# Graph network layers with edge scatter, gated node updates and normalization

A Trainium2 kernel in raw Bass, and a series of changes to it. Each change is traced through the code, then its result is given.

The kernel sorts edge records into blocks, builds node tables in DRAM and runs several message passes over tiles of 128 edges, followed by dense layers over pairs of 128-node blocks. The sync and Pool queues load tables and gather rows into an eight-slot ring; the tensor engine forms one-hot, transposed and dense products in eight PSUM banks; the scalar engine copies and activates them; the vector engine builds one-hots, adds and keeps the statistics. Node features stay in `x_sb`, per-block sums in `acc`, and `hq` and `staged_x` carry one half per block of a pair. Ordering between the engines is by hand-counted semaphores, many of them raised at the start by the number of free slots, so that the first turns pass their slot waits.

## The inputs

The reference program's inputs, by name, type and shape:

~~~text
x: float32 [6250, 256]
src: int32 [106250]
dst: int32 [106250]
edge_weight: float32 [106250]
L0_gnn_W6: float32 [256, 256]
L0_gnn_b6: float32 [256]
L0_gnn_W7: float32 [256, 256]
L0_gnn_b7: float32 [256]
L0_gnn_Wp: float32 [256, 256]
L0_gnn_bp: float32 [256]
L1_gnn_w1: float32 [256, 128]
L1_gnn_b1: float32 [128]
L1_gnn_w2: float32 [128, 256]
L1_gnn_b2: float32 [256]
L1_gnn_gcn_w: float32 [256, 1]
L1_gnn_gcn_b: float32 [1]
L2_gnn_W1: float32 [256, 512]
L2_gnn_b1: float32 [256]
L2_gnn_W2: float32 [256, 256]
L2_gnn_b2: float32 [256]
L2_gnn_w_ih: float32 [768, 256]
L2_gnn_w_hh: float32 [768, 256]
L2_gnn_b_ih: float32 [768]
L2_gnn_b_hh: float32 [768]
L2_gnn_gamma: float32 [256]
L2_gnn_beta: float32 [256]
L3_gnn_W_f: float32 [128, 256]
L3_gnn_W_b: float32 [128, 256]
L3_gnn_bias_param: float32 [256]
~~~

## The kernel

This version passes the check below. Parts that the changes do not touch are left out, as marked.

~~~python
from contextlib import ExitStack
import concourse.bass as bass
from concourse import mybir
ALU = mybir.AluOpType
ACT = mybir.ActivationFunctionType
AX_X = mybir.AxisListType.X
F32 = mybir.dt.float32
BF16 = mybir.dt.bfloat16
I32 = mybir.dt.int32
I16 = mybir.dt.int16
ds = bass.ds
P = 128
D = 256
GROUP = 4
RING = 8
SPAN = 24
CHUNK = 16
WORDS = 4
def apart(engine, sem):
    engine.sem_inc(sem, 1)
class Chain:
    def __init__(self, engine, sem):
        self.engine, self.sem, self.count, self.start = engine, sem, 0, None
    def link(self, instruction):
        instruction.then_inc(self.sem, 1)
        self.count += 1
        base = 0 if self.start is None else self.start
        self.engine.wait_ge(self.sem, base + self.count)
    def enter(self, turn, per_turn):
        self.before, self.per_turn = self.count, per_turn
        self.start, self.count = turn * per_turn + self.before, 0
    def leave(self, turns):
        assert self.count == self.per_turn, (self.count, self.per_turn)
        self.start, self.count = None, self.before + turns * self.per_turn
def build(nc, A, out):
    N, _ = A["x"].shape
    E = A["src"].shape[0]
    NB = -(-N // P)
    NBE = NB + NB % 2
    PAIRS = NBE // 2
    LAST = N - (NB - 1) * P
    J = -(-E // (P * SPAN)) * SPAN
    FULL = E // J
    TAIL = E - FULL * J
    T_MAX = (E + NB * (P - 1 + CHUNK - 1)) // P
    T = -(-T_MAX // SPAN) * SPAN
    TURNS = T // SPAN
    TG = -(-T // P)
    TC = TG * P
    GROUPS = SPAN // GROUP
    NROW = P * J // CHUNK
    ROW_PAD = NROW - P // CHUNK - 1
    assert ROW_PAD * CHUNK >= E and TAIL > 1
    rec_d = nc.dram_tensor("records_by_dst", [P * J, WORDS], F32).ap()
    rec_s = nc.dram_tensor("records_by_src", [P * J, WORDS], F32).ap()
    wt_dram = nc.dram_tensor("weights_transposed", [2, P, 2560], F32).ap()
    h6_dram = nc.dram_tensor("h6_table", [NBE * P, D], F32).ap()
    q_dram = nc.dram_tensor("q_table", [NBE * P, D], F32).ap()
    x2_dram = nc.dram_tensor("x2_table", [NBE * P, D], F32).ap()
    fwd_dram = nc.dram_tensor("fwd_table", [NBE * P, P], F32).ap()
    bwd_dram = nc.dram_tensor("bwd_table", [NBE * P, P], F32).ap()
    ctx = ExitStack()
    with ctx:
        def sb(name, shape, dt=F32):
            return ctx.enter_context(nc.sbuf_tensor(name, shape, dt))
        def sem(name):
            return ctx.enter_context(nc.semaphore(name))
        bank = [ctx.enter_context(nc.psum_tensor(f"bank{i}", [P, 512], F32)) for i in range(8)]
        NX = NBE * D
# ... lines 70 to 96 left out
        def part(n, dt=F32):
            a = big[:, at[0]:at[0] + n]
            at[0] += n
            return a if dt == F32 else a.bitcast(dt)
# ... lines 101 to 135 left out
        sm_i = {n: sb(n, [P, NB + 1], I32) for n in ("ti_a", "ti_b")}
        row_b, blk_c, ge_sum = sb("row_b", [P, TG]), sb("blk_c", [P, TG]), sb("ge_sum", [P, TG])
        win_i_d, win_i_s = sb("win_i_d", [P, TG, 8], I32), sb("win_i_s", [P, TG, 8], I32)
        table3 = sb("table3", [P, 3, NB + 1], BF16)
        viol, flag_i = sb("viol", [P, 1]), sb("flag_i", [P, 1], I32)
        stats, mv_one, mv = sb("stats", [P, 2, 6]), sb("mv_one", [P, 2, 2]), sb("mv", [P, NBE, 2])
        cols = sb("cols", [P, 16])
        gw_bc, gate_bc, bias_bc = sb("gw_bc", [P, D]), sb("gate_bc", [P, D]), sb("bias_bc", [P, D])
        junk = sb("junk", [P, 4, 64])
        rz = oh[:, 0:8, :].rearrange("p r n -> p (r n)").rearrange("p (q n) -> p q n", q=2)
        n_sb = oh[:, 8:12, :].rearrange("p r n -> p (r n)").rearrange("p (q n) -> p q n", q=2)
        cnt_c = sb("cnt_c", [P, 2, 2])
        names = """consts pads_set edges_in weights_in wt_turned wt_copied wt_stored dve_chain pe_chain waited pool_waited
        act_chain totals_ready prefix_done flag_sum flag_ready win_d_ready win_s_ready records_ready
        diag_ready blk_bcast slow_pos pos_s_ready scat_staged rec_d_done win_d_in
        win_s_in win_turned win_copied arrays_ready deg_oh deg_mm deg_done
        comb_v comb_t comb_c comb_s comb_done seg_oh seg_mm seg_cp seg_ready
        sg_oh sg_t sg_cp sg_mm sg_sel sg_ready l0_ready staged one_hot mm accd
        d_staged d_t d_at d_m d_h d_m2 d_h7 d_res x_in var_ready rstd_ready wb_in consts_in
# ... lines 155 to 158 left out
        S = {n: sem(n) for n in names}
# ... lines 160 to 163 left out
        W_OFF = {"W1": 0, "W2": 512, "ih": 768, "hh": 1536, "F": 2304, "B": 2432}
        NAT = {"W1": (0, 2, 512), "W2": (1024, 2, 256), "ih": (1536, 6, 256), "hh": (3072, 6, 256),
               "F": (4608, 1, 256), "B": (4864, 1, 256)}
        TURN = []
# ... lines 168 to 173 left out
        def dense_rows(dram, block_no):
            return dram[ds(block_no * P, P), :]
        @block.sync
        def _(sp):
# ... lines 178 to 180 left out
            CUT = FULL // 16 * 16
# ... lines 182 to 205 left out
            sp.wait_ge(S["scat_staged"], 2 * (J // RING + 1))
            sp.dma_start(x_sb[:, 0:NB - 1, :], A["x"][0:(NB - 1) * P, :].rearrange("(b p) f -> p b f", p=P)).then_inc(S["x_in"], 16)
            sp.dma_start(x_sb[0:LAST, NB - 1, :], A["x"][(NB - 1) * P:N, :]).then_inc(S["x_in"], 16)
            def store_h6(i, q):
                sp.wait_ge(S["d_h"], i * 2 + q + 1 + 2)
                sp.dma_start(dense_rows(h6_dram, i * 2 + q), hq[:, q, :]).then_inc(pair["h_out"][q], 16)
            with sp.Fori(0, PAIRS) as i:
                for q in range(2):
# ... lines 214 to 225 left out
            sp.wait_ge(S["x2_done"], 1)
            sp.dma_start(x2_dram.rearrange("(b p) f -> p b f", p=P), x_sb).then_inc(S["p_loaded"], 16)
            sp.wait_ge(S["p_loaded"], 16)
            def load_pair(i):
                for q in range(2):
                    sp.wait_ge(S["d_t"], i * 2 + q + 1 + 2 * NBE)
                    sp.dma_start(staged_x[:, q, :], dense_rows(x2_dram, i * 2 + q)).then_inc(pair["p_in"][q], 16)
            def store_q(i):
                for q in range(2):
                    sp.wait_ge(S["d_h"], i * 2 + q + 3 + NBE)
                    sp.dma_start(dense_rows(q_dram, i * 2 + q), hq[:, q, :]).then_inc(pair["tab_out"][q], 16)
            load_pair(0)
            with sp.Fori(1, PAIRS) as i:
# ... lines 239 to 243 left out
            sp.dma_start(whh, wt_dram[:, :, 1536:2304].rearrange("k p n -> p k n")).then_inc(S["w5_in"], 16)
            sp.dma_start(w2t, wt_dram[:, :, 512:768].rearrange("k p n -> p k n")).then_inc(S["w5_in"], 16)
            for t, n in ((b2_bc, "L2_gnn_b2"), (gamma_bc, "L2_gnn_gamma"), (beta_bc, "L2_gnn_beta")):
                sp.dma_start(t, A[n].partition_broadcast(P)).then_inc(S["w5_in"], 16)
# ... lines 248 to 250 left out
            with sp.Fori(0, PAIRS) as i:
                for q in range(2):
                    sp.wait_ge(S["g_xn"], i * 2 + q + 1)
                    sp.dma_start(hq[:, q, :], dense_rows(x2_dram, i * 2 + q)).then_inc(pair["x2_in"][q], 16)
            sp.wait_ge(S["g_xn"], NBE + 2)
            with sp.Fori(0, PAIRS) as i:
                for q in range(2):
                    sp.wait_ge(S["f_res"], i * 2 + q + 1)
                    sp.dma_start(hq[:, q, :], dense_rows(x2_dram, i * 2 + q)).then_inc(pair["x2b_in"][q], 16)
            sp.wait_ge(S["f_res"], NBE + 2)
            with sp.Fori(0, PAIRS) as i:
                for q in range(2):
                    n = i * 2 + q
                    sp.wait_ge(S["d_h"], n + 3 + 2 * NBE)
                    sp.dma_start(dense_rows(fwd_dram, n), hq[:, q, 0:P]).then_inc(pair["tab_out"][q], 16)
                    sp.dma_start(dense_rows(bwd_dram, n), hq[:, q, P:D]).then_inc(pair["tab_out"][q], 16)
            sp.wait_ge(S["final_ready"], 1)
            with sp.Fori(0, PAIRS) as i:
                for q in range(2):
                    n = i * 2 + q
                    sp.wait_ge(S["f_out"], n + 1)
                    sp.dma_start(hq[:, q, 0:P], dense_rows(fwd_dram, n)).then_inc(pair["fin_in"][q], 16)
                    sp.dma_start(hq[:, q, P:D], dense_rows(bwd_dram, n)).then_inc(pair["fin_in"][q], 16)
            with sp.Fori(0, PAIRS - 1) as i:
                for q in range(2):
# ... lines 276 to 282 left out
        def _(pool):
# ... lines 284 to 295 left out
            def windows(rec, index, win, done):
                rows = rec.rearrange("(r s) w -> r (s w)", s=CHUNK)
                flat = win.rearrange("p g s w -> p g (s w)")
                for g in range(TG):
                    for k in range(P // CHUNK):
                        w = CHUNK * WORDS
                        pool.indirect_dma_start(out=flat[:, g, k * w:(k + 1) * w], out_offset=None, in_=rows,
                                                in_offset=bass.IndirectOffsetOnAxis(ap=index[:, g, k:k + 1], axis=0)).then_inc(done, 16)
            pool.wait_ge(S["flag_ready"], 1)
            unsorted = pool.value_load(flag_i[0:1, 0:1], min_val=0, max_val=E)
            with pool.If(unsorted > 0):
                pool.wait_ge(S["slow_pos"], 1)
                with pool.Fori(0, J) as j:
                    pool.wait_ge(S["rec_d_done"], j * 16)
                    pool.tensor_copy(stage_i[:, 0, 0:1], pos_d[:, ds(j, 1)]).then_inc(S["slow_pos"], 1)
                    pool.tensor_copy(stage_r[:, 0, 0, :], pay[:, ds(j, 1), :].rearrange("p a w -> p (a w)")).then_inc(S["slow_pos"], 1)
                    pool.wait_ge(S["slow_pos"], j * 2 + 3)
                    apart(pool, S["pool_waited"])
                    pool.indirect_dma_start(out=rec_d, out_offset=bass.IndirectOffsetOnAxis(ap=stage_i[:, 0, 0:1], axis=0),
                                            in_=stage_r[:, 0, 0, :], in_offset=None).then_inc(S["rec_d_done"], 16)
                pool.wait_ge(S["rec_d_done"], J * 16)
            with pool.Else():
                pool.dma_start(rec_d.rearrange("(p j) w -> p (j w)", j=J), pay[:, 0:J, :].rearrange("p j w -> p (j w)")).then_inc(S["rec_d_done"], 16)
                pool.wait_ge(S["rec_d_done"], 16)
            pool.wait_ge(S["win_d_ready"], 1)
            windows(rec_d, win_i_d, win_d, S["win_d_in"])
            def stage_scatter(first, v):
                pool.tensor_copy(stage_i[:, v, :], pos_s[:, ds(first, RING)]).then_inc(S["scat_staged"], 1)
                pool.tensor_copy(stage_r[:, v, :, :], pay[:, ds(first, RING), :]).then_inc(S["scat_staged"], 1)
            def scatter_turn(i, first):
                for v in range(3):
                    pool.wait_ge(S["scat_staged"], i * 6 + 2 * v + 2)
# ... lines 328 to 347 left out
            def gathers(k, table, width, index, free, base, together=1):
                def stage(first, v):
                    pool.tensor_copy(stage_i[:, v, :], index[:, ds(first, RING)]).then_inc(S["staged"], 1)
                rounds = (T // RING + 1) * k
                if k:
                    pool.wait_ge(S["staged"], rounds)
                stage(0, 0)
                with pool.Fori(0, TURNS) as i:
                    for u in range(SPAN):
# ... lines 357 to 361 left out
                        pool.indirect_dma_start(out=gbuf[:, u % RING, 0:width], out_offset=None, in_=table,
                                                in_offset=bass.IndirectOffsetOnAxis(ap=stage_i[:, v, u % RING:u % RING + 1], axis=0)).then_inc(gd[u % RING], 16)
                        if u % RING == RING // 2 - 1:
                            stage(i * SPAN + RING * (v + 1), (v + 1) % 3)
# ... lines 366 to 379 left out
        def _(pe):
            regs = [pe.alloc_register(f"pe_blk{j}") for j in range(8)]
            pe.sem_inc(S["mm"], 8)
            pe.sem_inc(S["seg_mm"], 4)
            pe.sem_inc(S["deg_mm"], 4)
            pe.sem_inc(S["sg_t"], 2)
            pe.sem_inc(S["sg_mm"], 2)
            pe.sem_inc(S["d_t"], 2)
            pe.sem_inc(S["d_m"], 2)
            pe.sem_inc(S["d_m2"], 2)
            pe.sem_inc(S["l2_p"], 4)
            pe.sem_inc(S["l2_c"], 12)
            for n in ("g_t1", "g_m", "g_t2", "g_ab"):
                pe.sem_inc(S[n], 2)
            pe.wait_ge(S["consts"], 9)
            pe.wait_ge(S["weights_in"], 16 * len(NAT))
            for m, (a, _, _) in enumerate(TURN):
                if m >= 4:
                    pe.wait_ge(S["wt_copied"], m - 3)
                pe.transpose(bank[4 + m % 4][:, 0:P], w_nat[:, a:a + P], ident[:, :]).then_inc(S["wt_turned"], 1)
            pe.wait_ge(S["totals_ready"], 1)
            for k, tot in enumerate((sm["tot_d"], sm["tot_s"])):
                pe.matmul(bank[k][:, 0:NB], before[:, :], tot[:, 0:NB], start=True, stop=True)
                pe.matmul(bank[k][:, 64:64 + NB], ones[:, :], tot[:, 0:NB], start=True, stop=True)
            pe.matmul(bank[1][:, 128:129], ones[:, :], viol[:, :], start=True, stop=True).then_inc(S["prefix_done"], 1)
            for k in range(2):
                for g in range(TG):
                    pe.wait_ge(S["diag_ready"], k * TG + g + 1)
                    pe.matmul(bank[2 + g // 4][:, g % 4 * P:(g % 4 + 1) * P], ones[:, :], diag[:, g % 2, :],
                              start=True, stop=True).then_inc(S["blk_bcast"], 1)
            def turn_windows(win, words, done, fills):
                pe.wait_ge(done, 16 * TG * (P // CHUNK))
# ... lines 412 to 421 left out
            def segment_sums(k):
                pe.wait_ge(S["seg_ready"], k + 1)
                with pe.Fori(0, T // 8) as i:
                    for u in range(8):
                        n = i * 8 + T * k + u
                        if u % 4 == 0:
                            pe.wait_ge(S["seg_cp"], i * 2 + T // 4 * k + u // 4 + 1)
                        pe.wait_ge(S["seg_oh"], n + 1)
                        pe.matmul(bank[2 + u // 4][:, u % 4 * 4:u % 4 * 4 + 4], ohb[:, u % 4, :],
                                  parts[:, ds(i * 8 + u, 1), :].rearrange("p a w -> p (a w)"), start=True, stop=True).then_inc(S["seg_mm"], 1)
            def combine(k, turns):
                for g in range(TG):
                    pe.wait_ge(S["comb_v"], k + 1)
                    mm = pe.transpose(bank[4 + g // 4][:, g % 4 * P:(g % 4 + 1) * P], val_b[:, g * P:(g + 1) * P], ident[:, :])
                    if g in (3, TG - 1):
                        mm.then_inc(S["comb_t"], 1)
                pe.wait_ge(S["comb_c"], 2 * k + 2)
                for g in range(TG):
                    mm = pe.matmul(bank[1][:, 0:NB], val_a[:, g * P:(g + 1) * P], tile_oh[:, g, :], start=(g == 0), stop=(g == TG - 1))
                mm.then_inc(S["comb_done"], 1)
# ... lines 442 to 475 left out
            def scatter_pass(k, kk, width):
                with pe.Fori(0, TURNS) as i:
                    for u in range(SPAN):
                        n = i * SPAN + T * kk + u
                        pe.wait_ge(S["one_hot"], n + 1)
                        pe.wait_ge(gd[u % RING], i * 48 + 16 * (T // RING * k + u // RING + 1))
                        pe.wait_ge(S["accd"], n + 1)
                        pe.matmul(bank[u % 4][:, 0:width], oh[:, u % 4, :], gbuf[:, u % RING, 0:width],
                                  start=True, stop=True).then_inc(S["mm"], 1)
            def turn(n, q, src, b):
                for k in range(2):
                    mm = pe.transpose(bank[b][:, k * P:(k + 1) * P], src[:, k * P:(k + 1) * P], ident[:, :])
                mm.then_inc(S["d_t"], 1)
# ... lines 489 to 506 left out
            with pe.Fori(0, PAIRS) as i:
# ... lines 508 to 521 left out
                for q in range(2):
# ... lines 523 to 525 left out
                    for k in range(2):
                        pe.matmul(bank[2 + q][:, 0:D], h7t[:, q, k * P:(k + 1) * P], w1[:, k, :], start=(k == 0), stop=False)
                    pe.matmul(bank[2 + q][:, 0:D], ones[0:1, :], bias_rows[0:1, D:2 * D], start=False, stop=True).then_inc(S["d_m2"], 1)
            pe.matmul(bank[0][0:1, 256:256 + D], ones[:, 0:1], zeros[:, :], start=True, stop=False, skip_group_check=True)
            with pe.Fori(0, NBE) as b:
                pe.wait_ge(S["col_ready"], b + 1)
                pe.matmul(bank[0][0:1, 256:256 + D], ones[:, 0:1], x_sb[:, ds(b, 1), :].rearrange("p a f -> p (a f)"),
                          start=False, stop=False, skip_group_check=True).then_inc(S["col_done"], 1)
            pe.wait_ge(S["wb_in"], 32 + 64)
            pe.wait_ge(S["gate_step"], 1)
# ... lines 536 to 543 left out
            pe.matmul(bank[1][0:1, 128:128 + D], cols[:, 6:7], wbuf[:, 256:512], start=True, stop=False)
            pe.matmul(bank[1][0:1, 128:128 + D], ones[0:1, 0:1], bias_rows[0:1, 0:D], start=False, stop=True).then_inc(S["pe_chain"], 1)
            pe.wait_ge(S["gate_step"], 4)
            pe.matmul(bank[4][:, 0:D], ones[0:1, :], staged_x[0:1, 1, :], start=True, stop=True).then_inc(S["pe_chain"], 1)
            node_values(2)
            segment_sums(1)
# ... lines 550 to 552 left out
            with pe.Fori(0, PAIRS) as i:
# ... lines 554 to 558 left out
                for q in range(2):
                    n = i * 2 + q
                    pe.wait_ge(S["d_at"], n + 1 + 2 + 2 * NBE)
                    pe.wait_ge(S["d_h"], n + 1 + NBE)
                    pe.wait_ge(S["p_split"], n + 1)
                    for k in range(2):
                        pe.matmul(bank[2 + q][:, 0:D], turned[:, q, k * P:(k + 1) * P], w_ab[:, k, D:2 * D], start=(k == 0), stop=(k == 1))
                    for k in range(2):
                        pe.matmul(bank[6 + q][:, 0:D], turned[:, q, k * P:(k + 1) * P], w_ab[:, k, 0:D], start=(k == 0), stop=False)
                    pe.matmul(bank[6 + q][:, 0:D], ones[0:1, :], bias_rows[0:1, D:2 * D], start=False, stop=True).then_inc(S["d_m"], 1)
            pe.wait_ge(S["pass_ready"], 1)
            with pe.Fori(0, TURNS) as i:
                for g in range(GROUPS + 2):
# ... lines 572 to 575 left out
                        for u in range(GROUP):
                            mm = pe.transpose(bank[g % 2][:, u * P:(u + 1) * P], oh[:, (4 * g + u) % 12, :], ident[:, :])
                        mm.then_inc(S["l2_t"], 1)
                    if 1 <= g <= GROUPS:
                        h = g - 1
                        if h % 2 == 0:
                            pe.load(regs, blk_s[0:1, ds(i * SPAN + 4 * h, 8)])
                        pe.wait_ge(S["l2_cp"], m - 1 + 1 + 2)
                        for u in range(GROUP):
                            b = pe.snap(regs[4 * (h % 2) + u], min_val=0, max_val=NB - 1)
                            if u % 2 == 0:
                                pe.wait_ge(S["l2_add"], i * (SPAN // 2) + 2 * h + u // 2 + 3)
                            for s in range(3):
                                mm = pe.matmul(bank[2 + u // 2][:, u % 2 * D:(u % 2 + 1) * D], oht[:, h % 2, u * P:(u + 1) * P],
                                               p3[:, s, ds(b, 1), :].rearrange("p a f -> p (a f)"), start=(s == 0), stop=(s == 2))
                            if u % 2:
                                mm.then_inc(S["l2_p"], 1)
                    if g >= 2:
                        h = g - 2
                        for u in range(GROUP):
                            t = 4 * h + u
                            n = i * SPAN + t
                            pe.wait_ge(S["l2_silu"], i * (SPAN // 2) + t // 2 + 1)
                            pe.wait_ge(S["l2_acc"], n + 1)
                            pe.matmul(bank[4 + u][:, 0:D + 1], oh[:, t % 12, :], msg[:, t % RING, :], start=True, stop=True).then_inc(S["l2_c"], 1)
            pe.wait_ge(S["w5_in"], 16 * 9)
            with pe.Fori(0, PAIRS) as i:
                for q in range(2):
                    n = i * 2 + q
                    pe.wait_ge(S["g_agg"], n + 1)
                    pe.wait_ge(S["g_a1"], n + 1)
                    pe.wait_ge(S["g_ag2"], n + 1)
                    for k in range(2):
                        mm = pe.transpose(bank[q][:, k * P:(k + 1) * P], staged_x[:, q, k * P:(k + 1) * P], ident[:, :])
                    mm.then_inc(S["g_t1"], 1)
                for q in range(2):
                    n = i * 2 + q
                    pe.wait_ge(S["g_a1"], n + 1 + 2)
                    for k in range(2):
                        mm = pe.matmul(bank[q][:, D:2 * D], h7t[:, q, k * P:(k + 1) * P], w2t[:, k, :], start=(k == 0), stop=(k == 1))
                    mm.then_inc(S["g_m"], 1)
                for q in range(2):
                    n = i * 2 + q
                    b = bank[2] if q == 0 else bank[7]
                    pe.wait_ge(S["g_ag2"], n + 1 + 2)
                    pe.wait_ge(pair["x2_in"][q], i * 16 + 16)
                    pe.wait_ge(S["g_a2"], n + 1)
                    for k in range(2):
                        pe.transpose(b[:, k * P:(k + 1) * P], tmp_q[:, q, k * P:(k + 1) * P], ident[:, :])
# ... lines 625 to 627 left out
                for q in range(2):
# ... lines 629 to 640 left out
                    for k in range(2):
                        pe.matmul(B_b[:, D:2 * D], turned[:, q, (2 + k) * P:(3 + k) * P], whh[:, k, 2 * D:3 * D], start=(k == 0), stop=False)
                    pe.matmul(B_b[:, D:2 * D], ones[0:1, :], gru_bias[:, 5 * D:6 * D], start=False, stop=True).then_inc(S["g_ab"], 1)
            with pe.Fori(0, PAIRS) as i:
                for q in range(2):
# ... lines 646 to 649 left out
                for q in range(2):
                    n = i * 2 + q
                    pe.wait_ge(S["d_at"], n + 1 + 2 + 3 * NBE)
                    pe.wait_ge(S["d_h"], n + 1 + 2 * NBE)
                    for k in range(2):
                        mm = pe.matmul(bank[6 + q][:, 0:D], turned[:, q, k * P:(k + 1) * P], w0[:, k, :], start=(k == 0), stop=(k == 1))
# ... lines 656 to 659 left out
        def _(act):
            for n in ("seg_cp", "sg_cp", "d_at", "d_h", "d_h7", "l2_cp", "g_a1", "g_a2", "g_tanh"):
                act.sem_inc(S[n], 2)
            for m, (_, k, o) in enumerate(TURN):
                act.wait_ge(S["wt_turned"], m + 1)
                act.activation(w_tr[:, k, o:o + P], bank[4 + m % 4][:, 0:P], ACT.Copy).then_inc(S["wt_copied"], 1)
            def copy_windows(dests, fills):
                for dst in dests:
                    for lo in range(0, TG, 4):
                        n = min(4, TG - lo) * P
                        act.wait_ge(S["win_turned"], fills + 1)
                        act.activation(dst[:, lo * P:lo * P + n], bank[4 + fills % 4][:, 0:n], ACT.Copy).then_inc(S["wt_copied"], 1)
                        fills += 1
                return fills
            def copy_sums(k):
                with act.Fori(0, T // 8) as i:
                    for h in range(2):
                        act.wait_ge(S["seg_mm"], i * 8 + T * k + 4 * h + 4 + 4)
                        act.activation(tile_sums[:, ds(i * 8 + 4 * h, 4), :].rearrange("p t w -> p (t w)"),
                                       bank[2 + h][:, 0:16], ACT.Copy).then_inc(S["seg_cp"], 1)
            def copy_combine(k):
                for h in range(2):
                    n = (4 if h == 0 else TG - 4) * P
                    act.wait_ge(S["comb_t"], 2 * k + h + 1)
                    act.activation(val_a[:, h * 4 * P:h * 4 * P + n], bank[4 + h][:, 0:n], ACT.Copy).then_inc(S["comb_c"], 1)
            def copy_turned(k):
                with act.Fori(0, TURNS) as i:
                    for g in range(GROUPS):
                        m = i * GROUPS + T // GROUP * k + g
                        act.wait_ge(S["sg_t"], m + 1 + 2)
                        act.wait_ge(S["sg_mm"], m + 1)
                        act.activation(oht[:, g % 2, :], bank[2 + g % 2][:, 0:256].bitcast(BF16), ACT.Copy).then_inc(S["sg_cp"], 1)
            sqrts = [0]
            def square_root(x):
                sqrts[0] += 1
                act.wait_ge(S["sqrt_in"], sqrts[0])
                act.activation(x, x, ACT.Sqrt).then_inc(S["sqrt_out"], 1)
# ... lines 697 to 704 left out
            def copy_block(n, q):
                act.wait_ge(S["d_t"], n + 1 + 2)
                act.wait_ge(S["d_m"], n + 1)
                act.activation(turned[:, q, 0:D], bank[4 + q][:, 0:D], ACT.Copy).then_inc(S["d_at"], 1)
            def d1(i, first):
                for q in range(2):
                    copy_block(i * 2 + q, q)
                for q in range(2):
                    act.wait_ge(S["d_m"], i * 2 + q + 1 + 2)
                    if not first:
                        act.wait_ge(pair["h_out"][q], i * 16)
                    act.activation(hq[:, q, :], bank[6 + q][:, 0:D], ACT.Relu).then_inc(S["d_h"], 1)
            d1(0, True)
            with act.Fori(1, PAIRS) as i:
                d1(i, False)
            with act.Fori(0, PAIRS) as i:
                for q in range(2):
                    copy_block(i * 2 + q + NBE, q)
                for q in range(2):
# ... lines 724 to 726 left out
                    act.activation(h7t[:, q, 0:P], bank[6 + q][:, 0:P], ACT.Relu, bias=cols[:, 0:1])
                    act.activation(h7t[:, q, P:D], bank[6 + q][:, P:D], ACT.Relu, bias=cols[:, 1:2]).then_inc(S["d_h7"], 1)
            square_root(sm["rstd"][:, 0:NBE])
            square_root(sm["t_a"][:, 0:NBE])
            act.wait_ge(S["gate_step"], 1)
            act.wait_ge(S["pe_chain"], 1)
            act.activation(cols[:, 4:6], bank[1][:, 0:2], ACT.Copy).then_inc(S["gate_step"], 1)
            act.wait_ge(S["pe_chain"], 2)
            act.activation(cols[:, 6:7], bank[1][:, 4:5], ACT.Relu, bias=cols[:, 2:3]).then_inc(S["gate_step"], 1)
# ... lines 736 to 742 left out
            square_root(sm["rstd"][:, 0:NBE])
            def d4(i, first):
                for q in range(2):
                    copy_block(i * 2 + q + 2 * NBE, q)
                for q in range(2):
                    n = i * 2 + q
                    act.wait_ge(S["d_m"], n + 2 * NBE + 1 + 2)
                    if not first:
                        act.wait_ge(pair["tab_out"][q], i * 16)
                    act.activation(hq[:, q, :], bank[2 + q][:, 0:D], ACT.Copy).then_inc(S["d_h"], 1)
            d4(0, True)
            with act.Fori(1, PAIRS) as i:
                d4(i, False)
            with act.Fori(0, TURNS) as i:
                for g in range(GROUPS + 1):
                    m = i * GROUPS + g
                    if g < GROUPS:
                        act.wait_ge(S["l2_t"], m + 1)
                        act.wait_ge(S["l2_p"], i * (SPAN // 2) + 2 * g + 2)
                        act.activation(oht[:, g % 2, :], bank[g % 2][:, :], ACT.Copy).then_inc(S["l2_cp"], 1)
                    if g > 0:
                        for t in range(4 * (g - 1), 4 * g, 2):
                            act.wait_ge(S["l2_add"], i * (SPAN // 2) + t // 2 + 1 + 4)
                            both = msg[:, t % RING:t % RING + 2, 0:D]
                            act.activation(both, both, ACT.Silu).then_inc(S["l2_silu"], 1)
            with act.Fori(0, PAIRS) as i:
                for q in range(2):
                    n = i * 2 + q
                    act.wait_ge(S["g_t1"], n + 1 + 2)
                    act.wait_ge(S["g_m"], n + 1)
                    act.activation(h7t[:, q, :], bank[q][:, 0:D], ACT.Copy).then_inc(S["g_a1"], 1)
                for q in range(2):
                    n = i * 2 + q
                    act.wait_ge(S["g_t2"], n + 1 + 2)
                    act.wait_ge(S["g_ab"], n + 1)
                    act.activation(turned[:, q, :], (bank[2] if q == 0 else bank[7])[:, :], ACT.Copy).then_inc(S["g_a2"], 1)
                for q in range(2):
                    n = i * 2 + q
# ... lines 781 to 790 left out
                for q in range(2):
                    copy_block(i * 2 + q + 3 * NBE, q)
            square_root(sm["rstd"][:, 0:NBE])
        @block.vector
        def _(dve):
            chain = Chain(dve, S["dve_chain"])
            link = chain.link
            regs = [dve.alloc_register(f"dve_blk{j}") for j in range(8)]
            dve.sem_inc(S["accd"], 4)
            dve.sem_inc(S["l2_add"], 4)
            dve.sem_inc(S["l2_acc"], 4)
            for n in ("sg_sel", "d_res", "p_split", "g_ag2", "g_xn", "f_res", "f_out"):
                dve.sem_inc(S[n], 2)
            dve.memset(src_i, -1).then_inc(S["pads_set"], 1)
            dve.memset(dst_i, -1).then_inc(S["pads_set"], 1)
            dve.memset(w_nat_e, 0.0).then_inc(S["pads_set"], 1)
            dve.memset(dst_next, 1 << 20).then_inc(S["pads_set"], 1)
            dve.memset(zeros[:, :], 0.0)
            dve.memset(x_sb[:, NB - 1:NBE, :], 0.0)
            dve.memset(pay[:, 0:J, 3:4], 0.0)
            dve.memset(pay[:, J:J + RING, :], 0.0)
            dve.wait_ge(S["consts"], 9)
            dve.tensor_copy(ident_b[:, :], ident[:, :])
            dve.tensor_copy(iota[:, :], iota_i[:, :])
            dve.tensor_copy(iota_b[:, :], iota_i[:, :])
            dve.tensor_copy(tile_no[:, :], tile_no_i[:, :])
            link(dve.tensor_scalar(node_real[:, :], node_i[:, :], float(N), None, ALU.is_lt))
            dve.wait_ge(S["edges_in"], 16 * 12)
# ... lines 819 to 871 left out
            def place_blocks(k, blk):
                for g in range(TG):
                    if g >= 2 or k:
                        dve.wait_ge(S["blk_bcast"], k * TG + g - 1)
                    dve.tensor_scalar(diag[:, g % 2, :], ident[:, :], blk_c[:, g:g + 1], None, ALU.mult).then_inc(S["diag_ready"], 1)
                dve.wait_ge(S["blk_bcast"], (k + 1) * TG)
                dve.tensor_copy(blk[:, 0:512], bank[2][:, :])
                link(dve.tensor_copy(blk[:, 512:TC], bank[3][:, 0:TC - 512]))
# ... lines 880 to 916 left out
            def split3(dst, src, rest):
                link(dve.tensor_copy(dst(0), src))
                link(dve.tensor_tensor(rest, src, dst(0), ALU.subtract))
                link(dve.tensor_copy(dst(1), rest))
                link(dve.tensor_tensor(dst(2), rest, dst(1), ALU.subtract))
            part_of = lambda s: parts[:, :, s:s + 1].rearrange("p t a -> p (t a)")
            link(dve.memset(part_of(3), 1.0))
            def segment_onehots(k):
                dve.sem_inc(S["seg_ready"], 1)
                with dve.Fori(0, T // 8) as i:
                    for u in range(8):
                        dve.wait_ge(S["seg_mm"], i * 8 + T * k + u + 1)
                        dve.tensor_scalar(ohb[:, u % 4, :], iota_b[:, :], d_loc[:, ds(i * 8 + u, 1)], None, ALU.is_equal).then_inc(S["seg_oh"], 1)
                dve.wait_ge(S["seg_cp"], T // 4 * (k + 1) + 2)
            def combine(k, first, last, dst):
                w = lambda s: tile_sums[:, 0:T, s:s + 1].rearrange("p t a -> p (t a)")
                link(dve.tensor_copy(val_b[:, 0:T], w(first)))
                for s in range(first + 1, last + 1):
                    link(dve.tensor_tensor(val_b[:, 0:T], val_b[:, 0:T], w(s), ALU.add))
                link(dve.memset(val_b[:, T:TC], 0.0))
                dve.sem_inc(S["comb_v"], 1)
                dve.wait_ge(S["comb_done"], k + 1)
                link(dve.tensor_copy(dst[:, 0:NB], bank[1][:, 0:NB]))
# ... lines 940 to 987 left out
                    def add(u):
                        if u % RING == 0:
                            dve.load(regs, blk[0:1, ds(i * SPAN + u, RING)])
                        n = i * SPAN + T * k + u
                        b = dve.snap(regs[u % RING], min_val=0, max_val=NB - 1)
                        dve.wait_ge(S["mm"], n + 1 + 8)
                        dve.wait_ge(S["accd"], n + 4)
                        to = acc[:, ds(b, 1), lo:lo + width].rearrange("p a f -> p (a f)")
                        dve.tensor_tensor(to, bank[u % 4][:, 0:width], to, ALU.add).then_inc(S["accd"], 1)
# ... lines 997 to 1008 left out
            def stage_block(n, q, base):
                dve.wait_ge(S["d_t"], n + base + 1)
                dve.tensor_scalar(staged_x[:, q, :], acc[:, ds(n, 1), 0:D].rearrange("p a f -> p (a f)"), 1.0, None, ALU.mult).then_inc(S["d_staged"], 1)
            x_of = lambda n: x_sb[:, ds(n, 1), :].rearrange("p a f -> p (a f)")
            def statistics(n, q):
                apart(dve, S["waited"])
                link(dve.bn_stats(stats[:, q, :], x_of(n)))
                apart(dve, S["waited"])
                link(dve.bn_aggr(mv_one[:, q, :], stats[:, q, :]))
                return dve.tensor_scalar(mv[:, ds(n, 1), :].rearrange("p a w -> p (a w)"), mv_one[:, q, :], 1.0, None, ALU.mult)
            sqrts = [1]
            def square_root(x):
                sqrts[0] += 1
                dve.sem_inc(S["sqrt_in"], 1)
                dve.wait_ge(S["sqrt_out"], sqrts[0])
                link(dve.reciprocal(x, x))
            mean, rstd = sm["mean"][:, 0:NBE], sm["rstd"][:, 0:NBE]
            def normalizers(masked=False):
                link(dve.tensor_copy(mean, mv[:, :, 0:1].rearrange("p b a -> p (b a)")))
                link(dve.tensor_scalar(rstd, mv[:, :, 1:2].rearrange("p b a -> p (b a)"), 1e-5, None, ALU.add))
                square_root(rstd)
                if masked:
                    link(dve.tensor_tensor(rstd, rstd, node_real[:, :], ALU.mult))
            def normalize(to, n):
                return dve.tensor_scalar(to, x_of(n), mean[:, ds(n, 1)], rstd[:, ds(n, 1)], ALU.subtract, ALU.mult)
# ... lines 1034 to 1096 left out
            with dve.Fori(0, PAIRS) as i:
                chain.enter(i, 6)
                for q in range(2):
# ... lines 1100 to 1105 left out
                    link(dve.tensor_copy(s3(1), tmp_q[:, q, :]))
                    dve.tensor_tensor(s3(2), tmp_q[:, q, :], s3(1), ALU.subtract).then_inc(S["p_split"], 1)
            chain.leave(PAIRS)
            dve.wait_ge(S["p_split"], NBE + 2)
            link(dve.memset(msg[:, :, D:D + 1], 1.0))
            dve.sem_inc(S["pass_ready"], 1)
            with dve.Fori(0, TURNS) as i:
                for g in range(GROUPS + 2):
                    if g < GROUPS:
                        dve.wait_ge(S["l2_c"], i * SPAN + 4 * g + 4)
                        for u in range(GROUP):
                            t = 4 * g + u
                            dve.tensor_scalar(oh[:, t % 12, :], iota[:, :], s_loc[:, ds(i * SPAN + t, 1)], None, ALU.is_equal).then_inc(S["l2_oh"], 1)
                    if 1 <= g <= GROUPS:
                        for t in range(4 * (g - 1), 4 * g, 2):
                            dve.wait_ge(S["l2_p"], i * (SPAN // 2) + t // 2 + 1 + 4)
                            for w in range(t, t + 2):
                                dve.wait_ge(gd[w % RING], i * 48 + 16 * (T // RING * 2 + w // RING + 1))
                            dve.wait_ge(S["l2_c"], i * SPAN + t + 6)
                            both = slice(t % RING, t % RING + 2)
                            dve.tensor_tensor(msg[:, both, 0:D], bank[2 + t // 2 % 2][:, :].rearrange("p (r f) -> p r f", r=2),
                                              gbuf[:, both, 0:D], ALU.add).then_inc(S["l2_add"], 1)
                    if g >= 2:
                        for u in range(GROUP):
                            t = 4 * (g - 2) + u
                            if t % RING == 0:
                                dve.load(regs, blk_s[0:1, ds(i * SPAN + t, RING)])
                            n = i * SPAN + t
                            b = dve.snap(regs[t % RING], min_val=0, max_val=NB - 1)
                            dve.wait_ge(S["l2_c"], n + 1 + 12)
                            dve.wait_ge(S["l2_acc"], n + 4)
                            to = acc[:, ds(b, 1), :].rearrange("p a f -> p (a f)")
# ... lines 1138 to 1141 left out
            with dve.Fori(0, PAIRS) as i:
# ... lines 1143 to 1147 left out
                    link(dve.tensor_scalar(cnt_c[:, q, 0:1], cnt, 1e-8, None, ALU.add))
                    link(dve.reciprocal(cnt_c[:, q, 0:1], cnt_c[:, q, 0:1]))
                    link(dve.tensor_tensor(cnt_c[:, q, 1:2], cnt, cnt_c[:, q, 0:1], ALU.mult))
                    dve.tensor_scalar(staged_x[:, q, :], acc[:, ds(n, 1), 0:D].rearrange("p a f -> p (a f)"), cnt_c[:, q, 0:1],
                                      None, ALU.mult).then_inc(S["g_agg"], 1)
                for q in range(2):
                    n = i * 2 + q
                    dve.wait_ge(S["g_m"], n + 1 + 2)
                    dve.wait_ge(S["g_t2"], n + 1)
                    dve.scalar_tensor_tensor(tmp_q[:, q, :], b2_bc, cnt_c[:, q, 1:2], bank[q][:, D:2 * D],
                                             ALU.mult, ALU.add).then_inc(S["g_ag2"], 1)
                for q in range(2):
                    n = i * 2 + q
                    dve.wait_ge(S["g_rz"], n + 1)
                    link(dve.tensor_tensor(n_sb[:, q, :], bank[4 + 2 * q][:, D:2 * D], rz[:, q, 0:D], ALU.mult))
                    dve.tensor_tensor(n_sb[:, q, :], bank[4 + 2 * q][:, 0:D], n_sb[:, q, :], ALU.add).then_inc(S["g_n"], 1)
                for q in range(2):
                    n = i * 2 + q
                    dve.wait_ge(S["g_tanh"], n + 1 + 2)
# ... lines 1167 to 1174 left out
            with dve.Fori(0, PAIRS) as i:
                chain.enter(i, 12)
                for q in range(2):
# ... lines 1178 to 1182 left out
                    link(dve.tensor_tensor(x_of(n), x_of(n), hq[:, q, :], ALU.add))
                    statistics(n, q).then_inc(S["f_res"], 1)
            chain.leave(PAIRS)
            dve.wait_ge(S["f_res"], NBE + 2)
            normalizers()
            link(dve.tensor_scalar(sm["t_a"][:, 0:NBE], acc[:, :, D:D + 1].rearrange("p b a -> p (b a)"), 1.0, None, ALU.add))
# ... lines 1189 to 1191 left out
            scales = (sm["dis"], sm["ri"])
            def d6(i, first):
                chain.enter(i, 2)
                for q in range(2):
# ... lines 1196 to 1199 left out
                for q in range(2):
# ... lines 1201 to 1203 left out
                    dve.tensor_scalar(hq[:, q, 0:P], bank[6 + q][:, 0:P], scales[0][:, ds(n, 1)], None, ALU.mult)
                    dve.tensor_scalar(hq[:, q, P:D], bank[6 + q][:, P:D], scales[1][:, ds(n, 1)], None, ALU.mult).then_inc(S["d_h"], 1)
            with dve.Fori(0, PAIRS) as i:
                d6(i, False)
# ... lines 1208 to 1224 left out
            def last_norm(i, first):
                for q in range(2):
                    if not first:
                        dve.wait_ge(pair["y_out"][q], i * 16)
                    normalize(staged_x[:, q, :], i * 2 + q).then_inc(S["y_ready"], 1)
# ... lines 1230 to 1232 left out
INPUTS = ["x", "src", "dst", "edge_weight", "L0_gnn_W6", "L0_gnn_b6", "L0_gnn_W7", "L0_gnn_b7", "L0_gnn_Wp", "L0_gnn_bp",
# ... lines 1234 to 1236 left out
def kernel(**inputs):
# ... lines 1238 to 1242 left out
    for name in INPUTS:
        a = np.ascontiguousarray(inputs[name])
        arrays[f"in_{name}"] = a
        aps[name] = nc.dram_tensor(f"in_{name}", a.shape, mybir.dt.from_np(a.dtype), kind="ExternalInput").ap()
    out = nc.dram_tensor("out_0", inputs["x"].shape, F32, kind="ExternalOutput").ap()
# ... lines 1248 to 1250 left out
~~~

## The check

Each version is built for the chip and then run in the instruction-level simulator with its race detector on. The run must end, and the outputs must be finite and agree with the reference within bounds. A version can fail by a data race (a PSUM bank conflict among them), a semaphore race, a deadlock, NaN or inf, wrong values, a read of memory that it has not written, or a refusal by the build. The simulator fills memory that was never written with NaN and refuses most reads of bytes that still belong to an earlier tile.

## Change 1, to the kernel above

~~~diff
--- before.py
+++ after.py
@@ -257,7 +257,6 @@
                 for q in range(2):
                     sp.wait_ge(S["f_res"], i * 2 + q + 1)
                     sp.dma_start(hq[:, q, :], dense_rows(x2_dram, i * 2 + q)).then_inc(pair["x2b_in"][q], 16)
-            sp.wait_ge(S["f_res"], NBE + 2)
             with sp.Fori(0, PAIRS) as i:
                 for q in range(2):
                     n = i * 2 + q
~~~

The sync engine's `f_res` wait for `NBE + 2`, between the `x2b_in` loads and the stores to `fwd_dram` and `bwd_dram`, is removed. Two things are to be checked: whether the stores' `d_h` wait at `n + 3 + 2 * NBE` implies that every `f_res` increment has landed, and whether each `x2b_in` load of `hq` is consumed before `hq` is rewritten and stored.

`d_h` starts with 2 from `act.sem_inc`, and `d1` and `d4` add NBE each, giving 2 + 2 * NBE. The store of block n waits for `n + 3 + 2 * NBE`, so it needs n + 1 increments from `d6` on the vector queue. Ahead of `d6`, that queue stands at `dve.wait_ge(S["f_res"], NBE + 2)`. `f_res` is primed with 2 and raised once per block, so this wait ends only after all NBE increments. Any `d_h` value that releases a store therefore implies `f_res` at NBE + 2, which is what the removed sync wait asked for.

Each loaded half is read by `link(dve.tensor_tensor(x_of(n), x_of(n), hq[:, q, :], ALU.add))`. `link` waits for that add to finish, and only then does `statistics(n, q)` raise `f_res` for the block. With NBE increments in, every half of `hq` has been consumed. `d6` rewrites `hq[:, q, 0:P]` and `hq[:, q, P:D]` behind the vector engine's own `f_res` wait, and the stores follow its `d_h` increment. The two remaining waits carry the whole order.

Verdict: it passes the check.

Result: the version passed the check.

## Change 2, to the kernel above

~~~diff
--- before.py
+++ after.py
@@ -797,7 +797,7 @@
             link = chain.link
             regs = [dve.alloc_register(f"dve_blk{j}") for j in range(8)]
             dve.sem_inc(S["accd"], 4)
-            dve.sem_inc(S["l2_add"], 4)
+            dve.sem_inc(S["l2_add"], 8)
             dve.sem_inc(S["l2_acc"], 4)
             for n in ("sg_sel", "d_res", "p_split", "g_ag2", "g_xn", "f_res", "f_out"):
                 dve.sem_inc(S[n], 2)
@@ -806,7 +806,6 @@
             dve.memset(w_nat_e, 0.0).then_inc(S["pads_set"], 1)
             dve.memset(dst_next, 1 << 20).then_inc(S["pads_set"], 1)
             dve.memset(zeros[:, :], 0.0)
-            dve.memset(x_sb[:, NB - 1:NBE, :], 0.0)
             dve.memset(pay[:, 0:J, 3:4], 0.0)
             dve.memset(pay[:, J:J + RING, :], 0.0)
             dve.wait_ge(S["consts"], 9)
@@ -1117,14 +1116,14 @@
                             t = 4 * g + u
                             dve.tensor_scalar(oh[:, t % 12, :], iota[:, :], s_loc[:, ds(i * SPAN + t, 1)], None, ALU.is_equal).then_inc(S["l2_oh"], 1)
                     if 1 <= g <= GROUPS:
-                        for t in range(4 * (g - 1), 4 * g, 2):
-                            dve.wait_ge(S["l2_p"], i * (SPAN // 2) + t // 2 + 1 + 4)
-                            for w in range(t, t + 2):
-                                dve.wait_ge(gd[w % RING], i * 48 + 16 * (T // RING * 2 + w // RING + 1))
-                            dve.wait_ge(S["l2_c"], i * SPAN + t + 6)
-                            both = slice(t % RING, t % RING + 2)
-                            dve.tensor_tensor(msg[:, both, 0:D], bank[2 + t // 2 % 2][:, :].rearrange("p (r f) -> p r f", r=2),
-                                              gbuf[:, both, 0:D], ALU.add).then_inc(S["l2_add"], 1)
+                        for u in range(GROUP):
+                            t = 4 * (g - 1) + u
+                            n = i * SPAN + t
+                            dve.wait_ge(S["l2_p"], n + 1 + 8)
+                            dve.wait_ge(gd[t % RING], i * 48 + 16 * (T // RING * 2 + t // RING + 1))
+                            dve.wait_ge(S["l2_c"], n + 5)
+                            dve.tensor_tensor(msg[:, t % RING, 0:D], bank[2 + u // 2][:, u % 2 * D:(u % 2 + 1) * D],
+                                              gbuf[:, t % RING, 0:D], ALU.add).then_inc(S["l2_add"], 1)
                     if g >= 2:
                         for u in range(GROUP):
                             t = 4 * (g - 2) + u
@@ -1154,7 +1153,7 @@
                     n = i * 2 + q
                     dve.wait_ge(S["g_m"], n + 1 + 2)
                     dve.wait_ge(S["g_t2"], n + 1)
-                    dve.scalar_tensor_tensor(tmp_q[:, q, :], b2_bc, cnt_c[:, q, 1:2], bank[q][:, D:2 * D],
+                    dve.scalar_tensor_tensor(tmp_q[:, q, :], b2_bc, cnt_c[:, q, 1:2], bank[1][:, q * D:(q + 1) * D],
                                              ALU.mult, ALU.add).then_inc(S["g_ag2"], 1)
                 for q in range(2):
                     n = i * 2 + q
~~~

The vector engine's message add becomes per-tile with `l2_add` primed to 8, the `x_sb` memset goes, and `scalar_tensor_tensor` reads `bank[1]`. Two things are to be checked: whether the `l2_p` and `l2_add` thresholds match the increments raised, and whether every element of `x_sb[:, NB - 1:NBE, :]` is written before it is read.

The tensor engine still primes `l2_p` with 4 and raises it per pair, 4 + T / 2 in all, while vector tile n waits for n + 9, up to T + 8. The scalar engine's first Silu waits for `l2_add` at 5, and the priming of 8 already meets it. `scalar_tensor_tensor` also reads `bank[1][:, 0:D]` for q = 0, where the product is in `bank[0][:, D:2 * D]`. These are faults of the message pass and what follows it.

The loads fill `x_sb[:, 0:NB - 1, :]` and `x_sb[0:LAST, NB - 1, :]`. The removed memset covered the rest: partitions `LAST` to 127 of block NB - 1, and all of block NB when `NBE` rounds up. These are the padding rows, where `node_real` is 0.

Readers take them all the same. The column sum runs `pe.Fori(0, NBE)` over `x_sb[:, ds(b, 1), :]` on 128 partitions, and the sync engine stores the whole of `x_sb` to `x2_dram`. Before both, the vector engine's residual add reads and rewrites `x_of(n)` on all 128 partitions of every block, so the unwritten rows are read before the pass begins.

Verdict: it reads memory that it has not written, or goes out of bounds.

Result: the version read memory that it had not written, or went out of bounds.

~~~text
RuntimeError: Attempt to read data for sbuf tensor big (id: 6) accessed memory that's partially uninitialized
~~~

## Change 3, to the kernel above

~~~diff
--- before.py
+++ after.py
@@ -611,8 +611,9 @@
                 for q in range(2):
                     n = i * 2 + q
                     pe.wait_ge(S["g_a1"], n + 1 + 2)
+                    pe.wait_ge(S["g_ag2"], n + 1)
                     for k in range(2):
-                        mm = pe.matmul(bank[q][:, D:2 * D], h7t[:, q, k * P:(k + 1) * P], w2t[:, k, :], start=(k == 0), stop=(k == 1))
+                        mm = pe.matmul(bank[1][:, q * D:(q + 1) * D], h7t[:, q, k * P:(k + 1) * P], w2t[:, k, :], start=(k == 0), stop=(k == 1))
                     mm.then_inc(S["g_m"], 1)
                 for q in range(2):
                     n = i * 2 + q
~~~

The `w2t` products for both values of `q` move from `bank[q][:, D:2 * D]` into the halves of `bank[1]`, behind an added `g_ag2` wait. Two things are to be checked: whether the `scalar_tensor_tensor` filling `tmp_q` reads the columns that the matmul writes, and whether the `g_a1` copy of `bank[1][:, 0:D]` for `q = 1` precedes the product for `q = 0`.

The matmul now writes `bank[1][:, q * D:(q + 1) * D]`; the `scalar_tensor_tensor` reads `bank[q][:, D:2 * D]`. For q = 1 these are the same columns, 256 to 511 of bank 1. For q = 0 the product is in bank 1, columns 0 to 255, and the reader takes bank 0, columns 256 to 511. That is a fault, but its reader waits for `g_m`, which the product itself raises, so the write comes first.

In turn i the scalar engine copies `bank[0][:, 0:D]` and then `bank[1][:, 0:D]`. `g_a1` is primed with 2, so these copies bring it to 2i + 3 and 2i + 4. The product for q = 0 waits for `n + 1 + 2` = 2i + 3, the copy of bank 0 alone. The added `g_ag2` wait asks for 2i + 1; in turn 0 the priming of 2 meets it, and later it concerns an earlier turn.

Nothing in these waits holds the write into bank 1 behind the copy for q = 1. The Trainium skill (PSUM — Partial Sum Buffer) says that two engines on one bank and quadrant collide, reads included; here even the columns are the same.

Verdict: it fails with a data race.

Result: the version failed with a data race.

~~~text
PsumBankConflict: PSUM bank conflict (core 0): PE WRITE(bank1) and the earlier Activation READ(bank1) both use PSUM bank 1, partitions 0-31, and nothing orders them: the earlier instruction is Activation instruction #2192 and engine PE is only synchronized with Activation instructions through #2191. Two engines may not access one 2048-byte PSUM bank within the same 32-partition quadrant at the same time, reads included and whether or not their bytes overlap (here partitions 0-127 on Activation and 0-127 on PE): the bank is one single-ported RAM per partition and the hardware does not arbitrate. On trn2 the NEFF runs to completion and NRT reports TRAINIUM_NC_ERROR_TYPE_PSUM_COLLISION (NRT_EXEC_COMPLETED_WITH_ERR, code 1004), a colliding read can return corrupted data and a colliding Activation or DVE write is mostly dropped; measured for every pairing of a PE write, an Activation read or write and a DVE read or write in one block, clean across quadrants and across banks. Order the two with a semaphore wait, or put them on different banks. (neuron-cc's scheduler fences such pairs, in a pass concourse does not run; Tile serializes the accesses to each PSUM bank.)
[cut]
~~~
